# Folding the last layer's second layer-norm shift into the stored residual in the level-0 node phase, with the matching changes in the last node phase

A Trainium2 kernel in raw Bass, reviewed for correctness before it was run.

## The reference

~~~python
import numpy as np
import jax
import jax.numpy as jnp
def _softmax(x, axis=-1):
    return jax.nn.softmax(x, axis=axis)
def _gelu(x):
    return jax.nn.gelu(x, approximate=True)
def _silu(x):
    return jax.nn.silu(x)
def _sigmoid(x):
    return jax.nn.sigmoid(x)
def _layernorm(x, axis=-1, eps=1e-05):
    m = jnp.mean(x, axis=axis, keepdims=True)
    v = jnp.var(x, axis=axis, keepdims=True)
    return (x - m) / jnp.sqrt(v + eps)
def _scatter_add(tgt, idx, src, axis=0):
    return tgt.at[idx].add(src)
def _segment_sum(src, seg, n):
    return jax.ops.segment_sum(src, seg, n)
kernel_name = 'mk_gnn_preln_d2_gnn_r64_13b90e'
def setup_inputs(seed: int=0):
    np.random.seed(seed)
    _w = jnp.asarray
    def _rec_inputs():
        import jax
        import jax.numpy as jnp
        _gk = jax.random.key(seed)
        x = -0.000202 + 1 * jax.random.normal(jax.random.fold_in(_gk, 1), (50000, 128), jnp.float32)
        src = jax.random.randint(jax.random.fold_in(_gk, 2), (25000,), 0, 50000, jnp.int32)
        dst = jax.random.randint(jax.random.fold_in(_gk, 3), (25000,), 0, 50000, jnp.int32)
        _o = jnp.argsort(dst, stable=True)
        src = src[_o]
        dst = dst[_o]
        edge_attr_16 = jax.random.uniform(jax.random.fold_in(_gk, 12), (25000, 16), jnp.float32, 0.0, 1)
        return (x, src, dst, edge_attr_16)
    x, src, dst, edge_attr_16 = _rec_inputs()
    def _L0_gnn_setup():
        import jax, jax.numpy as jnp
        import numpy as np
        N, E = (50000, 12500)
        F_IN, D, H, FE = (128, 32, 4, 16)
        ALPHA = 0.2
        key = jax.random.key(seed)
        k1, k2, k3, k4, k5 = jax.random.split(key, 5)
        h = jax.random.normal(k1, (N, F_IN), dtype=jnp.float32)
        edge_index = jax.random.randint(k2, (2, E), 0, N, dtype=jnp.int64)
        edge_attr = jax.random.uniform(k3, (E, FE), dtype=jnp.float32)
        W = jax.random.normal(k4, (F_IN, H * D), dtype=jnp.float32) * 0.1
        a = jax.random.normal(k5, (H, 2 * D + FE), dtype=jnp.float32) * 0.1
        return {'h': h, 'edge_attr': edge_attr, 'W': W, 'a': a, 'edge_index': edge_index}
    _L0_gnn_all = _L0_gnn_setup()
    _L0_gnn_in = {k: v for k, v in _L0_gnn_all.items() if k in ('W', 'a')}
    del _L0_gnn_all
    def _L1_gnn_setup():
        import jax, jax.numpy as jnp
        import numpy as np
        N, E, D, H, L = (50000, 12500, 128, 8, 3)
        HD = D // H
        def _layernorm(h, gamma, beta, eps=1e-05):
            mu = h.mean(-1, keepdims=True)
            var = ((h - mu) ** 2).mean(-1, keepdims=True)
            return (h - mu) * jax.lax.rsqrt(var + eps) * gamma + beta
        def _forward(x, src, dst, Wemb, Wq, bq, Wk, bk, Wv, bv, Wo, bo, ln1_g, ln1_b, W1, b1, W2, b2, ln2_g, ln2_b):
            n = x.shape[0]
            scale = np.float32(np.sqrt(HD))
            h = x @ Wemb
            for l in range(L):
                Q = (h @ Wq[l] + bq[l]).reshape(n, H, HD)
                K = (h @ Wk[l] + bk[l]).reshape(n, H, HD)
                V = (h @ Wv[l] + bv[l]).reshape(n, H, HD)
                score = jnp.einsum('ehd,ehd->eh', K[src], Q[dst]) / scale
                score = jnp.exp(jnp.clip(score, -5.0, 5.0))
                wV = jax.ops.segment_sum(V[src] * score[:, :, None], dst, num_segments=n)
                z = jax.ops.segment_sum(score, dst, num_segments=n)
                attn = (wV / (z[:, :, None] + 1e-06)).reshape(n, D)
                h = _layernorm(h + attn @ Wo[l] + bo[l], ln1_g[l], ln1_b[l])
                ffn = jax.nn.relu(h @ W1[l] + b1[l]) @ W2[l] + b2[l]
                h = _layernorm(h + ffn, ln2_g[l], ln2_b[l])
            return h
        key = jax.random.key(seed)
        ks = jax.random.split(key, 16)
        s = 1.0 / np.sqrt(D)
        g = lambda k, shape, sc: jax.random.normal(k, shape, jnp.float32) * sc
        return {'x': g(ks[0], (N, D), 1.0), 'src': jax.random.randint(ks[1], (E,), 0, N, jnp.int32), 'dst': jax.random.randint(ks[2], (E,), 0, N, jnp.int32), 'Wemb': g(ks[3], (D, D), s), 'Wq': g(ks[4], (L, D, D), s), 'bq': jnp.zeros((L, D), jnp.float32), 'Wk': g(ks[5], (L, D, D), s), 'bk': jnp.zeros((L, D), jnp.float32), 'Wv': g(ks[6], (L, D, D), s), 'bv': jnp.zeros((L, D), jnp.float32), 'Wo': g(ks[7], (L, D, D), s), 'bo': jnp.zeros((L, D), jnp.float32), 'ln1_g': jnp.ones((L, D), jnp.float32), 'ln1_b': jnp.zeros((L, D), jnp.float32), 'W1': g(ks[8], (L, D, 2 * D), s), 'b1': jnp.zeros((L, 2 * D), jnp.float32), 'W2': g(ks[9], (L, 2 * D, D), 1.0 / np.sqrt(2 * D)), 'b2': jnp.zeros((L, D), jnp.float32), 'ln2_g': jnp.ones((L, D), jnp.float32), 'ln2_b': jnp.zeros((L, D), jnp.float32)}
    _L1_gnn_all = _L1_gnn_setup()
    _L1_gnn_in = {k: v for k, v in _L1_gnn_all.items() if k in ('Wemb', 'Wq', 'bq', 'Wk', 'bk', 'Wv', 'bv', 'Wo', 'bo', 'ln1_g', 'ln1_b', 'W1', 'b1', 'W2', 'b2', 'ln2_g', 'ln2_b')}
    del _L1_gnn_all
    return {'x': x, 'src': src, 'dst': dst, 'edge_attr_16': edge_attr_16, 'L0_gnn_W': _L0_gnn_in['W'], 'L0_gnn_a': _L0_gnn_in['a'], 'L1_gnn_Wemb': _L1_gnn_in['Wemb'], 'L1_gnn_Wq': _L1_gnn_in['Wq'], 'L1_gnn_bq': _L1_gnn_in['bq'], 'L1_gnn_Wk': _L1_gnn_in['Wk'], 'L1_gnn_bk': _L1_gnn_in['bk'], 'L1_gnn_Wv': _L1_gnn_in['Wv'], 'L1_gnn_bv': _L1_gnn_in['bv'], 'L1_gnn_Wo': _L1_gnn_in['Wo'], 'L1_gnn_bo': _L1_gnn_in['bo'], 'L1_gnn_ln1_g': _L1_gnn_in['ln1_g'], 'L1_gnn_ln1_b': _L1_gnn_in['ln1_b'], 'L1_gnn_W1': _L1_gnn_in['W1'], 'L1_gnn_b1': _L1_gnn_in['b1'], 'L1_gnn_W2': _L1_gnn_in['W2'], 'L1_gnn_b2': _L1_gnn_in['b2'], 'L1_gnn_ln2_g': _L1_gnn_in['ln2_g'], 'L1_gnn_ln2_b': _L1_gnn_in['ln2_b']}
def reference(x, src, dst, edge_attr_16, L0_gnn_W, L0_gnn_a, L1_gnn_Wemb, L1_gnn_Wq, L1_gnn_bq, L1_gnn_Wk, L1_gnn_bk, L1_gnn_Wv, L1_gnn_bv, L1_gnn_Wo, L1_gnn_bo, L1_gnn_ln1_g, L1_gnn_ln1_b, L1_gnn_W1, L1_gnn_b1, L1_gnn_W2, L1_gnn_b2, L1_gnn_ln2_g, L1_gnn_ln2_b):
    import jax
    import jax.numpy as jnp
    def _L0_gnn_ref(h, edge_attr, W, a, edge_index):
        import jax, jax.numpy as jnp
        import numpy as np
        N, E = (50000, 12500)
        F_IN, D, H, FE = (128, 32, 4, 16)
        ALPHA = 0.2
        src = edge_index[0]
        dst = edge_index[1]
        Wh = (h @ W).reshape(N, H, D)
        Wh_i = Wh[src]
        Wh_j = Wh[dst]
        a_i, a_j, a_e = (a[:, :D], a[:, D:2 * D], a[:, 2 * D:])
        e = jnp.einsum('ehd,hd->eh', Wh_i, a_i) + jnp.einsum('ehd,hd->eh', Wh_j, a_j) + jnp.einsum('ef,hf->eh', edge_attr, a_e)
        e = jnp.where(e > 0, e, ALPHA * e)
        attention = jax.nn.softmax(e, axis=1)
        msg = attention[:, :, None] * Wh_j
        h_prime = jax.ops.segment_sum(msg, src, num_segments=N)
        out = h_prime.reshape(N, H * D)
        return jax.nn.elu(out)
    def _L1_gnn_ref(x, src, dst, Wemb, Wq, bq, Wk, bk, Wv, bv, Wo, bo, ln1_g, ln1_b, W1, b1, W2, b2, ln2_g, ln2_b):
        import jax, jax.numpy as jnp
        import numpy as np
        N, E, D, H, L = (50000, 12500, 128, 8, 3)
        HD = D // H
        def _layernorm(h, gamma, beta, eps=1e-05):
            mu = h.mean(-1, keepdims=True)
            var = ((h - mu) ** 2).mean(-1, keepdims=True)
            return (h - mu) * jax.lax.rsqrt(var + eps) * gamma + beta
        def _forward(x, src, dst, Wemb, Wq, bq, Wk, bk, Wv, bv, Wo, bo, ln1_g, ln1_b, W1, b1, W2, b2, ln2_g, ln2_b):
            n = x.shape[0]
            scale = np.float32(np.sqrt(HD))
            h = x @ Wemb
            for l in range(L):
                Q = (h @ Wq[l] + bq[l]).reshape(n, H, HD)
                K = (h @ Wk[l] + bk[l]).reshape(n, H, HD)
                V = (h @ Wv[l] + bv[l]).reshape(n, H, HD)
                score = jnp.einsum('ehd,ehd->eh', K[src], Q[dst]) / scale
                score = jnp.exp(jnp.clip(score, -5.0, 5.0))
                wV = jax.ops.segment_sum(V[src] * score[:, :, None], dst, num_segments=n)
                z = jax.ops.segment_sum(score, dst, num_segments=n)
                attn = (wV / (z[:, :, None] + 1e-06)).reshape(n, D)
                h = _layernorm(h + attn @ Wo[l] + bo[l], ln1_g[l], ln1_b[l])
                ffn = jax.nn.relu(h @ W1[l] + b1[l]) @ W2[l] + b2[l]
                h = _layernorm(h + ffn, ln2_g[l], ln2_b[l])
            return h
        return _forward(x, src, dst, Wemb, Wq, bq, Wk, bk, Wv, bv, Wo, bo, ln1_g, ln1_b, W1, b1, W2, b2, ln2_g, ln2_b)
    edge_index = jnp.stack([src, dst])
    h = jnp.maximum(_layernorm(x, axis=-1), 0.0)
    x = x + _L0_gnn_ref(h, edge_attr_16, L0_gnn_W, L0_gnn_a, edge_index)
    h = jnp.maximum(_layernorm(x, axis=-1), 0.0)
    x = x + _L1_gnn_ref(h, src, dst, L1_gnn_Wemb, L1_gnn_Wq, L1_gnn_bq, L1_gnn_Wk, L1_gnn_bk, L1_gnn_Wv, L1_gnn_bv, L1_gnn_Wo, L1_gnn_bo, L1_gnn_ln1_g, L1_gnn_ln1_b, L1_gnn_W1, L1_gnn_b1, L1_gnn_W2, L1_gnn_b2, L1_gnn_ln2_g, L1_gnn_ln2_b)
    return x
_drawn_inputs = setup_inputs
def setup_inputs(seed=0):
    import zlib
    import numpy as np
    out = dict(_drawn_inputs(seed))
    spreads = {'L1_gnn_bq': (0.0, 0.8),
     'L1_gnn_bk': (0.0, 0.8),
     'L1_gnn_bv': (0.0, 0.1),
     'L1_gnn_bo': (0.0, 0.1),
     'L1_gnn_ln1_g': (1.0, 0.2),
     'L1_gnn_ln1_b': (0.0, 0.1),
     'L1_gnn_b1': (0.0, 0.1),
     'L1_gnn_b2': (0.0, 0.1),
     'L1_gnn_ln2_g': (1.0, 0.2),
     'L1_gnn_ln2_b': (0.0, 0.1)}
    factors = {'edge_attr_16': 4.865}
    for name, (base, spread) in spreads.items():
        noise = np.random.default_rng([zlib.crc32(name.encode()), seed]).standard_normal(out[name].shape)
        drawn = base * np.exp(spread * noise) if base else spread * noise
        out[name] = jnp.asarray(drawn.astype(out[name].dtype))
    for name, factor in factors.items():
        out[name] = (out[name] * factor).astype(out[name].dtype)
    return out
~~~

## The kernel before

This version passed the check below.

Parts that the change does not touch are left out, as marked.

~~~python
from contextlib import ExitStack
import numpy as np
import concourse.bass as bass
from concourse import mybir
P = 128
TE = 2
TN = 4
TURN = 4
D = 128
H0, D0 = 4, 32
FE = 16
H1, D1 = 8, 16
MW = D + H1
LAYERS = 3
ALPHA = 0.2
LN_EPS = 1e-5
Z_EPS = 1e-6
CLIP = 5.0
EXP_AND_LN = "natural_log_exp_and_others"
SCALE = float(np.sqrt(D1))
ALU = mybir.AluOpType
ACT = mybir.ActivationFunctionType
AX = mybir.AxisListType
# ... lines 24 to 27 left out
class Step:
# ... lines 29 to 40 left out
    def landed(self, n=16):
        return (self.pair + (self.layer * self.steps // 2 + 1)) * n
    def landed_before(self, n=16):
        return (self.pair + self.layer * self.steps // 2) * n
    def landed_two_before(self, n=16):
# ... lines 46 to 52 left out
def last_step(steps, layer):
    return Step((steps - 1) // TURN, (steps - 1) % TURN, steps, layer)
def run_steps(engine, steps, stages, layer=0):
    least, most = min(a for a, _ in stages), max(a for a, _ in stages)
    first, last = -most, steps - least
# ... lines 58 to 73 left out
class Core:
    def __init__(self, nc, ctx):
        self.nc, self.ctx, self.kept = nc, ctx, {}
    def sb(self, name, shape, dt=F32):
        if name not in self.kept:
            self.kept[name] = self.ctx.enter_context(self.nc.sbuf_tensor(name, shape, dt))
        return self.kept[name]
    def sem(self, name):
        if name not in self.kept:
            self.kept[name] = self.ctx.enter_context(self.nc.semaphore(name))
# ... lines 84 to 96 left out
def held(core, engine, *counts):
    kept = [core.count(engine, n, v) for n, v in enumerate(counts)]
    engine.wait_ge(core.sem("consts_made"), 5)
    return kept
def over_tiles(row, tiles):
    return row.unsqueeze(1).to_broadcast([P, tiles, row.shape[-1]])
def over_lanes(heads, width):
    return heads.unsqueeze(len(heads.shape)).to_broadcast([*heads.shape, width])
def setup_phase(core, w, trash_row, zero_width, zero_parts):
# ... lines 106 to 149 left out
    with nc.Block() as block:
        @block.scalar
        def _(act):
            act.wait_ge(dve_made, 1)
            for c in range(zero_parts.shape[0]):
                act.dma_start(zero_parts[c], zeros[:, 0:zero_parts.shape[-1]]).then_inc(core.sem("zeroed_0"), 16)
        @block.sync
        def _(sp):
# ... lines 158 to 162 left out
        def _(pool):
            nc.gpsimd.memset(ident[:], 0.0).then_inc(pool_made, 1)
            nc.gpsimd.memset(later[:], 1.0).then_inc(pool_made, 1)
            pool.wait_ge(pool_made, 2)
            nc.gpsimd.affine_select(out=ident[:], in_=ident[:], compare_op=ALU.not_equal, fill=1.0, base=0,
                                    pattern=[[-1, P]], channel_multiplier=1).then_inc(pool_made, 1)
            nc.gpsimd.affine_select(out=later[:], in_=later[:], compare_op=ALU.is_gt, fill=0.0, base=0,
                                    pattern=[[1, P]], channel_multiplier=-1).then_inc(pool_made, 1)
            nc.gpsimd.iota(trash_i[:], [[0, 1]], base=trash_row, channel_multiplier=1).then_inc(pool_made, 1)
        @block.vector
        def _(dve):
# ... lines 174 to 232 left out
def refine_root(core, nc, dve, st, prefix, var, guess, rs, stage):
    guessed, refined = core.sem(f"{prefix}_guessed"), core.sem(f"{prefix}_refined")
    square, off, shifted = (core.sb(f"{prefix}_{n}", [P, var.shape[-1]]) for n in ("square", "off", "shifted"))
    if stage == 0:
        nc.vector.tensor_scalar(shifted[:], var, LN_EPS, None, ALU.add).then_inc(core.sem(f"{prefix}_var_shifted"), 1)
    elif stage == 1:
        dve.wait_ge(guessed, st.done())
        nc.vector.tensor_tensor(square[:], guess[:], guess[:], ALU.mult).then_inc(refined, 1)
    elif stage == 2:
        dve.wait_ge(core.sem(f"{prefix}_var_shifted"), st.done())
        dve.wait_ge(refined, st.done(3) - 2)
        nc.vector.scalar_tensor_tensor(out=off[:], in0=square[:], scalar=-0.5, in1=shifted[:], op0=ALU.mult,
# ... lines 245 to 249 left out
def match_edges(core, nc, dve, st, prefix, ids, rows, match):
    for t in range(TE):
        nc.vector.tensor_scalar(match[:, st.slot, t], rows[:, st.slot, t * P:(t + 1) * P],
                                ids[:, st.place, t:t + 1], None, ALU.is_equal).then_inc(core.sem(f"{prefix}_matched"), 1)
def count_later(core, nc, dve, st, prefix, match):
    later, others = core.sb("later", [P, P]), core.sb("pick_others", [P, TE])
    scratch = core.sb("pick_scratch", [P, TE, P])
    dve.wait_ge(core.sem(f"{prefix}_matched"), st.done(TE))
    if not st.first:
        dve.wait_ge(core.sem(f"{prefix}_chained"), st.done(3) - 3)
    for t in range(TE):
        nc.vector.tensor_tensor_reduce(out=scratch[:, t], in0=match[:, st.slot, t], in1=later[:], scale=1.0, scalar=0.0,
                                       op0=ALU.mult, op1=ALU.add, accum_out=others[:, t:t + 1]
                                       ).then_inc(core.sem(f"{prefix}_counted"), 1)
def pick_targets(core, nc, dve, st, prefix, ids, target):
    trash = core.sb("trash", [P, 1])
# ... lines 266 to 276 left out
    if st.place_reused:
        dve.wait_ge(core.sems(f"{prefix}_added")[st.slot], st.landed_two_before(16 * TE))
    nc.vector.tensor_scalar(target[:, st.place], moved[:], trash[:, 0:1], None, ALU.add).then_inc(picked, 1)
def gather_and_add(core, nc, pool, steps, layer, prefix, lag, source, table, zeroed, zero_parts, ends, rows_in,
                   users, sums, target):
# ... lines 282 to 285 left out
    def gather(st, t):
# ... lines 287 to 292 left out
        for c in (t, TE + t):
            nc.gpsimd.indirect_dma_start(
                rows_in[:, k, c], None, source, bass.IndirectOffsetOnAxis(ap=ends[:, k, c:c + 1].bitcast(U32), axis=0)
            ).then_inc(gathered[k], 16)
    def add(st, t):
        k = st.slot
        if t == 0:
# ... lines 300 to 308 left out
        nc.gpsimd.indirect_dma_start(
            table, bass.IndirectOffsetOnAxis(ap=target[:, st.place, t:t + 1].bitcast(U32), axis=0), sums[:, st.place, t], None,
            compute_op=ALU.add).then_inc(added[k], 16)
    stages = []
    for t in range(TE):
# ... lines 314 to 318 left out
def l0_edge_phase(core, w, steps, x, table, zero_parts, to_zero):
# ... lines 320 to 348 left out
    with nc.Block() as block:
        @block.sync
        def _(sp):
            zeroed = core.sem("zeroed_1")
            def load(st):
                if st.place_reused:
                    used, previous = held(core, sp, st.place_landed_before(16 * 2 * TE), st.turn_before())
                    sp.wait_ge(gathered[st.place], used)
                    sp.wait_ge(cast, previous)
                sp.dma_start(ends[:, st.place], w["ends"][st.index]).then_inc(ends_landed[st.place], 16)
            def load_rows(st):
                k = st.slot
                if st.reused:
                    before, = held(core, sp, st.before(TE))
                    sp.wait_ge(matched, before)
                sp.dma_start(equal_rows[:, k], w["src_rows"][st.index].partition_broadcast(P)).then_inc(rows_landed[k], 16)
                if st.reused:
                    before, = held(core, sp, st.before())
                    sp.wait_ge(projected, before)
                sp.dma_start(attr[0:FE, k], w["attr_T"][:, bass.ds(st.index * (TE * P), TE * P)]).then_inc(attr_landed[k], 16)
            def zero(st):
                sp.dma_start(to_zero[st.index], zeros[:]).then_inc(zeroed, 16)
            run_steps(sp, steps, [(2, load), (0, load_rows), (0, zero)])
        @block.gpsimd
# ... lines 373 to 376 left out
        def _(dve):
# ... lines 378 to 394 left out
            def normalise(st):
                k = st.slot
                dve.wait_ge(core.sem("e0_refined"), st.done(3))
                if st.reused:
                    dve.wait_ge(turned, st.before())
# ... lines 400 to 419 left out
            def sum_heads(st):
                dve.wait_ge(exped, st.done())
                nc.vector.tensor_reduce(total[:], grown[:, st.slot], AX.X, ALU.add).then_inc(chain, 1)
            def invert(st):
                dve.wait_ge(chain, st.done(5) - 2)
# ... lines 425 to 434 left out
            refinements = [lambda st, n=n: refine(n, st) for n in range(4)]
            run_steps(dve, steps, [
                (0, statistics), (-2, leak), (0, moments), (-2, find_top), (0, refinements[0]), (-2, centre),
                (-2, find_matches), (0, refinements[1]), (-2, sum_heads), (0, refinements[2]), (-2, invert),
# ... lines 439 to 441 left out
        def _(act):
# ... lines 443 to 457 left out
            def sums_out(st):
                act.wait_ge(merged, st.done())
                if st.place_reused:
                    act.wait_ge(added[st.slot], st.landed_two_before(16 * TE))
                nc.scalar.copy(sums[:, st.place], ps_m(st.slot)).then_inc(summed, 1)
            run_steps(act, steps, [(0, root), (-2, exp), (-1, logits), (0, relu_turned), (-2, sums_out)])
        @block.tensor
        def _(pe):
            def turn(st):
                k = st.slot
                pe.wait_ge(normed, st.done(2 * TE))
                if st.reused:
                    pe.wait_ge(relued, st.before())
                for c in range(2 * TE):
                    mm = nc.tensor.transpose(ps_t(k)[:, c * P:(c + 1) * P], n_in[:, k, c], ident[:])
                mm.then_inc(turned, 1)
            def project(st):
                k = st.slot
                pe.wait_ge(relued, st.done())
                pe.wait_ge(attr_landed[k], st.landed())
                if st.reused:
                    pe.wait_ge(weighed, st.before())
                    pe.wait_ge(logits_out, st.before())
                for t in range(TE):
                    nc.tensor.matmul(ps_w(k)[:, t, 0:D + H0], x_t[:, k, (TE + t) * P:(TE + t + 1) * P], w0[:],
                                     start=True, stop=False)
                    nc.tensor.matmul(ps_w(k)[:, t, D:D + H0], x_t[:, k, t * P:(t + 1) * P], wi[:],
                                     start=False, stop=False)
                    mm = nc.tensor.matmul(ps_w(k)[:, t, D:D + H0], attr[:, k, t * P:(t + 1) * P], ae[:],
                                          start=False, stop=True)
                mm.then_inc(projected, 1)
            def merge(st):
                k = st.slot
                pe.wait_ge(weighed, st.done())
                pe.wait_ge(matched, st.done(TE))
                if st.reused:
                    pe.wait_ge(summed, st.before())
                for t in range(TE):
                    mm = nc.tensor.matmul(ps_m(k)[:, t], match[:, k, t], msg[:, k, t], start=True, stop=True)
                mm.then_inc(merged, 1)
            run_steps(pe, steps, [(0, turn), (-2, merge), (0, project)])
def l0_node_phase(core, w, steps, x, table, x1_table, h_table):
    nc, psum = core.nc, core.psum
    ident, wemb, ones = core.sb("ident", [P, P]), core.sb("wemb", [P, D]), core.sb("ones", [P, P], BF16)
    bo_row = core.sb("bias_b", [P, LAYERS * 5 * D], BF16)[:, 3 * D:4 * D]
    node = lambda name: core.sb(name, [P, 2, TN, D])
    o_in, x_in, low, e_low, high = node("n_a"), node("n_b"), node("n_c"), node("n_d"), node("n_e")
    x1, n1, n1t, h_out, lift = node("n_f"), node("n_g"), node("n_h"), node("n_i"), node("n_j")
    stats, mv = core.sb("n_stats", [P, TN, 6]), core.sb("n_mv", [P, 2, TN, 2])
    guess, rs = core.sb("n_guess", [P, TN]), core.sb("n_rs", [P, TN])
    ps_t = lambda k: psum[:, k].rearrange("p (t n) -> p t n", t=TN)
    ps_h = lambda k: psum[:, 2 + k].rearrange("p (t n) -> p t n", t=TN)
    per_step = lambda t: t[0:steps * TN * P, :].rearrange("(s p j) d -> s p j d", p=P, j=TN)
    o_landed, x_landed = core.sems("n0_o_landed"), core.sems("n0_x_landed")
    x1_stored, h_stored = core.sems("n0_x1_stored"), core.sems("n0_h_stored")
    lowed, lifted, highed, exped, x1_made, stated, aggregated, normed, turned, relued, embedded, h_made = (
        core.sem("n0_" + n) for n in ("lowed", "lifted", "highed", "exped", "x1_made", "stated", "aggregated",
                                      "normed", "turned", "relued", "embedded", "h_made"))
    with nc.Block() as block:
        @block.sync
        def _(sp):
            def load(st):
                k = st.slot
                if st.reused:
                    before, = held(core, sp, st.before())
                    sp.wait_ge(highed, before)
                    sp.wait_ge(lowed, before)
                    sp.wait_ge(lifted, before)
                sp.dma_start(o_in[:, k], per_step(table)[st.index]).then_inc(o_landed[k], 16)
                sp.dma_start(x_in[:, k], per_step(x)[st.index]).then_inc(x_landed[k], 16)
            def store(st):
                k = st.slot
                ready, = held(core, sp, st.done())
                sp.wait_ge(x1_made, ready)
                sp.dma_start(per_step(x1_table)[st.index], x1[:, k]).then_inc(x1_stored[k], 16)
            def store_h(st):
                k = st.slot
                ready, = held(core, sp, st.done())
                sp.wait_ge(h_made, ready)
                sp.dma_start(per_step(h_table)[st.index], h_out[:, k]).then_inc(h_stored[k], 16)
            run_steps(sp, steps, [(-3, store_h), (0, store), (4, load)])
            end = last_step(steps, 0)
            for k in range(2):
                sp.wait_ge(x1_stored[k], end.landed())
                sp.wait_ge(h_stored[k], end.landed())
        @block.vector
        def _(dve):
            def add(st):
                k = st.slot
                dve.wait_ge(exped, st.done())
                dve.wait_ge(highed, st.done())
                if st.reused:
                    dve.wait_ge(normed, st.before(TN))
                    dve.wait_ge(x1_stored[k], st.landed_before())
                nc.vector.scalar_tensor_tensor(out=x1[:, k], in0=e_low[:, k], scalar=-1.0, in1=high[:, k],
                                               op0=ALU.add, op1=ALU.add).then_inc(x1_made, 1)
            def statistics(st):
                k = st.slot
                dve.wait_ge(x1_made, st.done())
                for j in range(TN):
                    nc.vector.bn_stats(stats[:, j], x1[:, k, j]).then_inc(stated, 1)
            def moments(st):
                k = st.slot
                all_stated, = held(core, dve, st.done(TN))
                dve.wait_ge(stated, all_stated)
                for j in range(TN):
                    nc.vector.bn_aggr(mv[:, k, j], stats[:, j]).then_inc(aggregated, 1)
            def normalise(st):
                k = st.slot
                dve.wait_ge(core.sem("n0_refined"), st.done(3))
                if st.reused:
                    dve.wait_ge(turned, st.before())
                for j in range(TN):
                    nc.vector.tensor_scalar(n1[:, k, j], x1[:, k, j], mv[:, k, j, 0:1], rs[:, j:j + 1],
                                            ALU.subtract, ALU.mult).then_inc(normed, 1)
            def refine(stage, st):
                if stage == 0:
                    dve.wait_ge(aggregated, st.done(TN))
                refine_root(core, nc, dve, st, "n0", mv[:, st.slot, :, 1], guess, rs, stage)
            refinements = [lambda st, n=n: refine(n, st) for n in range(4)]
            run_steps(dve, steps, [(-1, refinements[0]), (-1, refinements[1]), (0, add), (-1, refinements[2]),
                                   (0, statistics), (-1, refinements[3]), (0, moments), (-1, normalise)])
        @block.gpsimd
        def _(pool):
            def residual(st):
                k = st.slot
                pool.wait_ge(lifted, st.done())
                pool.wait_ge(x_landed[k], st.landed())
                if st.reused:
                    pool.wait_ge(x1_made, st.before())
                nc.gpsimd.tensor_tensor(high[:, k], lift[:, k], x_in[:, k], ALU.add).then_inc(highed, 1)
            run_steps(pool, steps, [(2, residual)])
        @block.scalar
        def _(act):
            act.preload_act_table_set(EXP_AND_LN)
            def split(st):
                k = st.slot
                act.wait_ge(o_landed[k], st.landed())
                if st.reused:
                    act.wait_ge(exped, st.before())
                    act.wait_ge(highed, st.before())
                nc.scalar.activation(low[:, k], o_in[:, k], ACT.Relu, scale=-1.0).then_inc(lowed, 1)
                nc.scalar.activation(lift[:, k], o_in[:, k], ACT.Relu).then_inc(lifted, 1)
                act.wait_ge(lowed, st.done())
                if st.reused:
                    act.wait_ge(x1_made, st.before())
                nc.scalar.activation(e_low[:, k], low[:, k], ACT.Exp, scale=-1.0).then_inc(exped, 1)
            def root(st):
                act.wait_ge(aggregated, st.done(TN))
                guess_root(core, nc, act, st, "n0", mv[:, st.slot, :, 1], guess)
            def relu_turned(st):
                act.wait_ge(turned, st.done())
                if st.reused:
                    act.wait_ge(embedded, st.before())
                nc.scalar.activation(n1t[:, st.slot], ps_t(st.slot), ACT.Relu).then_inc(relued, 1)
            def h_ready(st):
                act.wait_ge(embedded, st.done())
                if st.reused:
                    act.wait_ge(h_stored[st.slot], st.landed_before())
                nc.scalar.copy(h_out[:, st.slot], ps_h(st.slot)).then_inc(h_made, 1)
            run_steps(act, steps, [(0, root), (2, split), (-1, relu_turned), (-2, h_ready)])
        @block.tensor
        def _(pe):
            def turn(st):
                k = st.slot
                pe.wait_ge(normed, st.done(TN))
                if st.reused:
                    pe.wait_ge(relued, st.before())
                for j in range(TN):
                    mm = nc.tensor.transpose(ps_t(k)[:, j], n1[:, k, j], ident[:])
                mm.then_inc(turned, 1)
            def embed(st):
                k = st.slot
                pe.wait_ge(relued, st.done())
                if st.reused:
                    pe.wait_ge(h_made, st.before())
                nc.tensor.matmul(ps_h(k), ones[:], over_tiles(bo_row, TN), start=True, stop=False)
                for j in range(TN):
                    mm = nc.tensor.matmul(ps_h(k)[:, j], n1t[:, k, j], wemb[:], start=False, stop=(j == TN - 1))
                mm.then_inc(embedded, 1)
            run_steps(pe, steps, [(-1, turn), (-2, embed)])
def l1_edge_phase(core, w, steps, layer, h_table, table, to_zero):
    nc, psum = core.nc, core.psum
# ... lines 641 to 657 left out
    (cast, turned, turned_out, queried, projected, q_out, matched, picked, multiplied, scored, clip_done, exped, weighed,
     merged, summed) = (core.sem("e1_" + n) for n in
                        ("cast", "turned", "turned_out", "queried", "projected", "q_out", "matched", "picked",
                         "multiplied", "scored", "clipped", "exped", "weighed", "merged", "summed"))
    with nc.Block() as block:
        @block.sync
        def _(sp):
            zeroed = core.sem(f"zeroed_{layer + 2}")
            def load(st):
                if st.place_reused:
                    used, previous = held(core, sp, st.place_landed_before(16 * 2 * TE), st.turn_before())
                    sp.wait_ge(gathered[st.place], used)
                    sp.wait_ge(cast, previous)
                sp.dma_start(ends[:, st.place], w["ends"][st.index]).then_inc(ends_landed[st.place], 16)
            def load_rows(st):
                k = st.slot
                if st.reused:
                    before, = held(core, sp, st.before(TE))
                    sp.wait_ge(matched, before)
                sp.dma_start(equal_rows[:, k], w["dst_rows"][st.index].partition_broadcast(P)).then_inc(rows_landed[k], 16)
            def zero(st):
                sp.dma_start(to_zero[st.index], core.sb("zeros", [P, to_zero.shape[-1]])[:]).then_inc(zeroed, 16)
            run_steps(sp, steps, [(2, load), (0, load_rows)] + [(0, zero)] * (to_zero is not None), layer)
        @block.gpsimd
        def _(pool):
            gather_and_add(core, nc, pool, steps, layer, "e1", 3, h_table, table,
                           core.sem(f"zeroed_{layer + 1}"), steps, ends, h_in, ("e1_turned", 1),
                           sums, target)
        @block.vector
        def _(dve):
            def message(st):
# ... lines 689 to 702 left out
                nc.vector.tensor_reduce(score[:], prod[:].rearrange("p t (h d) -> p t h d", h=H1), AX.X,
                                        ALU.add).then_inc(scored, 1)
                dve.wait_ge(scored, st.done())
                nc.vector.tensor_scalar(clipped[:, k], score[:], CLIP * SCALE, -CLIP * SCALE, ALU.min,
# ... lines 707 to 739 left out
        def _(pe):
# ... lines 741 to 758 left out
            def project(st):
                k = st.slot
                pe.wait_ge(turned_out, st.done())
                if st.reused:
                    pe.wait_ge(weighed, st.before())
                    pe.wait_ge(q_out, st.before())
                nc.tensor.matmul(ps_q(k), ones[:], over_tiles(bias[:, 2 * D:3 * D], TE), start=True, stop=False)
                for t in range(TE):
                    mm = nc.tensor.matmul(ps_q(k)[:, t], h_t[:, k, (TE + t) * P:(TE + t + 1) * P], wkvq[:, 2 * D:],
                                          start=False, stop=(t == TE - 1))
                mm.then_inc(queried, 1)
                nc.tensor.matmul(ps_kv(k), ones[:], over_tiles(bias[:, 0:2 * D], TE), start=True, stop=False)
                for t in range(TE):
                    mm = nc.tensor.matmul(ps_kv(k)[:, t], h_t[:, k, t * P:(t + 1) * P], wkvq[:, 0:2 * D],
                                          start=False, stop=(t == TE - 1))
                mm.then_inc(projected, 1)
            run_steps(pe, steps, [(0, turn), (0, project), (-1, merge)], layer)
def l1_node_phase(core, w, steps, layer, table, h_table, x1_table, out):
    nc, psum = core.nc, core.psum
# ... lines 778 to 781 left out
    b1col = core.sb("b1_col", [P, LAYERS, 2])[:, layer]
    g1rows, g2rows, b2rows = (core.sb(f"{n}_rows", [P, LAYERS, D])[:, layer] for n in ("ln1_g", "ln2_g", "ln2_b"))
    bias = core.sb("bias_b", [P, LAYERS * 5 * D], BF16)[:].rearrange("p (l n) -> p l n", l=LAYERS)[:, layer]
    last = layer == LAYERS - 1
    node = lambda name: core.sb(name, [P, 2, TN, D])
    h_in, att, att_t, r1, n1, n1t = node("n_a"), node("n_b"), node("n_c"), node("n_d"), node("n_e"), node("n_f")
    n2, h_out, x1_in, h1, r2 = node("n_g"), node("n_h"), node("n_i"), node("n_j"), node("n_k")
    agg = core.sb("agg", [P, 2, TN, MW])
    hidden = core.sb("hidden", [P, 2, 2, TN * P])
# ... lines 791 to 801 left out
    ps_f = lambda k: by_tile(6 + k)
    per_step = lambda t: t[0:steps * TN * P, :].rearrange("(s p j) d -> s p j d", p=P, j=TN)
    agg_landed, h_landed, x1_landed = core.sems("n1_agg_landed"), core.sems("n1_h_landed"), core.sems("n1_x1_landed")
    stored = core.sems("n1_stored")
    (z_made, rz_made, att_made, att_turned, att_out, o_made, r_made, stated, aggregated, rooted, inverted, normed,
     n1_turned, n1_out, up, relued, ffn_made, carried, r2_made, stated2, aggregated2, rooted2, inverted2, shifted2, normed2, scaled,
     h_made) = (core.sem("n1_" + n) for n in
                ("z_made", "rz_made", "att_made", "att_turned", "att_out", "o_made", "r_made", "stated",
                 "aggregated", "rooted", "inverted", "normed", "n1_turned", "n1_out", "up", "relued", "ffn_made",
                 "carried", "r2_made", "stated2", "aggregated2", "rooted2", "inverted2", "shifted2", "normed2", "scaled", "h_made"))
    with nc.Block() as block:
        @block.sync
        def _(sp):
            def load(st):
                k = st.slot
                if st.reused:
                    before, = held(core, sp, st.before())
                    sp.wait_ge(att_made, before)
                sp.dma_start(agg[:, k], per_step(table)[st.index]).then_inc(agg_landed[k], 16)
            def load_h(st):
                k = st.slot
                if st.reused:
                    before, = held(core, sp, st.before())
                    sp.wait_ge(r_made, before)
                sp.dma_start(h_in[:, k], per_step(h_table)[st.index]).then_inc(h_landed[k], 16)
            def store(st):
                k = st.slot
                ready, = held(core, sp, st.done())
                sp.wait_ge(h_made, ready)
                if not last:
                    sp.dma_start(per_step(h_table)[st.index], h_out[:, k]).then_inc(stored[k], 16)
                elif isinstance(st.index, int) and (st.index + 1) * TN * P > out.shape[0]:
                    rows = out.shape[0] - st.index * TN * P
                    sp.dma_start(out[st.index * TN * P:, :].rearrange("(p j) d -> p j d", j=TN),
                                 h_out[0:rows // TN, k]).then_inc(stored[k], 16)
                else:
                    whole = out[0:out.shape[0] // (TN * P) * (TN * P), :]
                    sp.dma_start(whole.rearrange("(s p j) d -> s p j d", p=P, j=TN)[st.index],
                                 h_out[:, k]).then_inc(stored[k], 16)
            def load_x1(st):
                k = st.slot
                if not (isinstance(st.pair, int) and st.pair == 0):
                    before, = held(core, sp, st.before())
                    sp.wait_ge(h_made, before)
                sp.dma_start(x1_in[:, k], per_step(x1_table)[st.index]).then_inc(x1_landed[k], 16)
            run_steps(sp, steps, [(3, load), (2, load_h), (-5, store)] + [(-3, load_x1)] * last, layer)
            end = last_step(steps, layer)
            for k in range(2):
                sp.wait_ge(stored[k], end.landed())
        @block.gpsimd
        def _(pool):
            def attend(st):
                k = st.slot
                pool.wait_ge(agg_landed[k], st.landed())
                pool.wait_ge(rz_made, st.done())
                if st.reused:
                    pool.wait_ge(att_turned, st.before())
                nc.gpsimd.tensor_tensor(att[:, k].rearrange("p j (h d) -> p j h d", h=H1),
                                        agg[:, k, :, 0:D].rearrange("p j (h d) -> p j h d", h=H1),
                                        over_lanes(rz[:, k], D1), ALU.mult).then_inc(att_made, 1)
            def carry(st):
                k = st.slot
                pool.wait_ge(normed, st.done(TN))
                if st.reused:
                    pool.wait_ge(r2_made, st.before())
                nc.gpsimd.tensor_tensor(h1[:, k], n1[:, k], over_tiles(g1rows, TN), ALU.mult).then_inc(carried, 1)
            def finish(st):
                k = st.slot
                pool.wait_ge(normed2, st.done(TN))
                if st.reused:
                    pool.wait_ge(stored[k], st.landed_before())
                nc.gpsimd.tensor_tensor(h_out[:, k], n2[:, k], over_tiles(g2rows, TN), ALU.mult).then_inc(scaled, 1)
                pool.wait_ge(scaled, st.done())
                nc.gpsimd.tensor_tensor(h_out[:, k], h_out[:, k], over_tiles(b2rows, TN), ALU.add).then_inc(
                    scaled if last else h_made, 1)
            def finish_last(st):
                k = st.slot
                pool.wait_ge(normed2, st.done(TN))
                if st.reused:
                    pool.wait_ge(stored[k], st.landed_before())
                base = st.index * 2 + layer * steps
                nc.gpsimd.tensor_tensor(h_out[:, k], n2[:, k], over_tiles(g2rows, TN), ALU.mult).then_inc(scaled, 1)
                pool.wait_ge(scaled, base + 1)
                nc.gpsimd.tensor_tensor(h_out[:, k], h_out[:, k], over_tiles(b2rows, TN), ALU.add).then_inc(scaled, 1)
                pool.wait_ge(scaled, base + 2)
                pool.wait_ge(x1_landed[k], (st.pair + 1) * 16)
                nc.gpsimd.tensor_tensor(h_out[:, k], h_out[:, k], x1_in[:, k], ALU.add).then_inc(h_made, 1)
            run_steps(pool, steps, [(-1, carry), (2, attend), (-4, finish_last if last else finish)], layer)
        @block.vector
        def _(dve):
            def add1(st):
                k = st.slot
                dve.wait_ge(o_made, st.done())
                dve.wait_ge(h_landed[k], st.landed())
                if st.reused:
                    dve.wait_ge(normed, st.before(TN))
                nc.vector.tensor_tensor(r1[:, k], ps_o(k), h_in[:, k], ALU.add).then_inc(r_made, 1)
            def add2(st):
                k = st.slot
                dve.wait_ge(ffn_made, st.done())
                dve.wait_ge(carried, st.done())
                if st.reused:
                    dve.wait_ge(normed2, st.before(TN))
                nc.vector.tensor_tensor(r2[:, k], ps_f(k), h1[:, k], ALU.add).then_inc(r2_made, 1)
            def statistics1(st):
                dve.wait_ge(r_made, st.done())
                for j in range(TN):
                    nc.vector.bn_stats(stats[:, j], r1[:, st.slot, j]).then_inc(stated, 1)
            def statistics2(st):
                dve.wait_ge(r2_made, st.done())
                for j in range(TN):
                    nc.vector.bn_stats(stats2[:, j], r2[:, st.slot, j]).then_inc(stated2, 1)
            def moments1(st):
                all_stated, = held(core, dve, st.done(TN))
                dve.wait_ge(stated, all_stated)
                for j in range(TN):
                    nc.vector.bn_aggr(mv[:, st.slot, j], stats[:, j]).then_inc(aggregated, 1)
            def moments2(st):
                if not st.first:
                    all_stated, used = held(core, dve, st.done(TN), st.done() - 1)
                    dve.wait_ge(shifted2, used)
                else:
                    all_stated, = held(core, dve, st.done(TN))
                dve.wait_ge(stated2, all_stated)
                for j in range(TN):
                    nc.vector.bn_aggr(mv2[:, st.slot, j], stats2[:, j]).then_inc(aggregated2, 1)
            def weights(st):
                dve.wait_ge(agg_landed[st.slot], st.landed())
                if not st.first:
                    dve.wait_ge(rz_made, st.done() - 1)
                nc.vector.tensor_scalar(z[:], agg[:, st.slot, :, D:], Z_EPS, None, ALU.add).then_inc(z_made, 1)
            def invert1(st):
                dve.wait_ge(rooted, st.done())
# ... lines 935 to 953 left out
            def normalise(st):
# ... lines 955 to 960 left out
                for j in range(TN):
                    nc.vector.tensor_scalar(n1[:, k, j], r1[:, k, j], mv[:, k, j, 0:1], rs[:, j:j + 1],
                                            ALU.subtract, ALU.mult).then_inc(normed, 1)
            run_steps(dve, steps, [(0, add1), (-3, add2), (0, statistics1), (-3, statistics2), (0, moments1),
                                   (-3, moments2), (2, weights), (0, invert1), (-3, invert2), (2, invert_weights),
                                   (-3, shift), (0, normalise)], layer)
        @block.scalar
        def _(act):
# ... lines 969 to 995 left out
            def normalise2(st):
                k = st.slot
                act.wait_ge(shifted2, st.done())
                if st.reused:
                    act.wait_ge(h_made, st.before())
                for j in range(TN):
                    nc.scalar.activation(n2[:, k, j], r2[:, k, j], ACT.Identity, bias=shift2[:, k, j:j + 1],
                                         scale=rs2[:, k, j:j + 1]).then_inc(normed2, 1)
            run_steps(act, steps, [(-2, relu), (-1, n1_to_sbuf), (1, att_to_sbuf), (-4, normalise2), (0, root),
                                   (-3, root2)], layer)
        @block.tensor
# ... lines 1007 to 1050 left out
def build(nc, w, out):
# ... lines 1052 to 1054 left out
    scratch = lambda name, rows, cols: nc.dram_tensor(name, (rows, cols), F32).ap()
    sums0 = scratch("l0_sums", node_rows + P, D)
    zero_width = -(-(node_rows + P) * MW // (P * edge_steps))
    flat1 = [nc.dram_tensor(f"l1_sums_{l}", (edge_steps * P * zero_width,), F32).ap() for l in range(LAYERS)]
# ... lines 1059 to 1061 left out
    with ExitStack() as ctx:
        core = Core(nc, ctx)
        core.psum = ctx.enter_context(nc.psum_tensor("psum", [P, 8, 512], F32))
# ... lines 1065 to 1073 left out
def kernel(**inputs):
# ... lines 1075 to 1107 left out
    for name, v in arrays.items():
        v = _np.ascontiguousarray(v)
        given[f"in_{name}"] = v
        w[name] = nc.dram_tensor(f"in_{name}", v.shape, _mybir.dt.from_np(v.dtype), kind="ExternalInput").ap()
    out = nc.dram_tensor("out", (nodes, D), _mybir.dt.float32, kind="ExternalOutput").ap()
# ... lines 1113 to 1116 left out
~~~

## The change

The last layer ended with three dependent GpSimd passes per step: scale, shift, then add the stored residual. The shift is a constant row, so it can be added once to the residual when `l0_node_phase` writes `x1_table`. A new GpSimd stage `keep` writes `x1 + ln2_b` of the last layer into its own double buffer, and the store reads that buffer. `finish_last` then needs only the scale and one add, while the layer norm of level 0 still reads the unshifted `x1`.

~~~diff
--- before.py
+++ after.py
@@ -499,11 +499,13 @@
 def l0_node_phase(core, w, steps, x, table, x1_table, h_table):
     nc, psum = core.nc, core.psum
     ident, wemb, ones = core.sb("ident", [P, P]), core.sb("wemb", [P, D]), core.sb("ones", [P, P], BF16)
     bo_row = core.sb("bias_b", [P, LAYERS * 5 * D], BF16)[:, 3 * D:4 * D]
+    last_shift = core.sb("ln2_b_rows", [P, LAYERS, D])[:, LAYERS - 1]
     node = lambda name: core.sb(name, [P, 2, TN, D])
     o_in, x_in, low, e_low, high = node("n_a"), node("n_b"), node("n_c"), node("n_d"), node("n_e")
     x1, n1, n1t, h_out, lift = node("n_f"), node("n_g"), node("n_h"), node("n_i"), node("n_j")
+    kept, x1_kept = node("n_k"), core.sem("n0_x1_kept")
     stats, mv = core.sb("n_stats", [P, TN, 6]), core.sb("n_mv", [P, 2, TN, 2])
     guess, rs = core.sb("n_guess", [P, TN]), core.sb("n_rs", [P, TN])
     ps_t = lambda k: psum[:, k].rearrange("p (t n) -> p t n", t=TN)
     ps_h = lambda k: psum[:, 2 + k].rearrange("p (t n) -> p t n", t=TN)
@@ -527,10 +529,10 @@
                 sp.dma_start(x_in[:, k], per_step(x)[st.index]).then_inc(x_landed[k], 16)
             def store(st):
                 k = st.slot
                 ready, = held(core, sp, st.done())
-                sp.wait_ge(x1_made, ready)
-                sp.dma_start(per_step(x1_table)[st.index], x1[:, k]).then_inc(x1_stored[k], 16)
+                sp.wait_ge(x1_kept, ready)
+                sp.dma_start(per_step(x1_table)[st.index], kept[:, k]).then_inc(x1_stored[k], 16)
             def store_h(st):
                 k = st.slot
                 ready, = held(core, sp, st.done())
                 sp.wait_ge(h_made, ready)
@@ -547,9 +549,9 @@
                 dve.wait_ge(exped, st.done())
                 dve.wait_ge(highed, st.done())
                 if st.reused:
                     dve.wait_ge(normed, st.before(TN))
-                    dve.wait_ge(x1_stored[k], st.landed_before())
+                    dve.wait_ge(x1_kept, st.before())
                 nc.vector.scalar_tensor_tensor(out=x1[:, k], in0=e_low[:, k], scalar=-1.0, in1=high[:, k],
                                                op0=ALU.add, op1=ALU.add).then_inc(x1_made, 1)
             def statistics(st):
                 k = st.slot
@@ -585,9 +587,15 @@
                 pool.wait_ge(x_landed[k], st.landed())
                 if st.reused:
                     pool.wait_ge(x1_made, st.before())
                 nc.gpsimd.tensor_tensor(high[:, k], lift[:, k], x_in[:, k], ALU.add).then_inc(highed, 1)
-            run_steps(pool, steps, [(2, residual)])
+            def keep(st):
+                k = st.slot
+                pool.wait_ge(x1_made, st.done())
+                if st.reused:
+                    pool.wait_ge(x1_stored[k], st.landed_before())
+                nc.gpsimd.tensor_tensor(kept[:, k], x1[:, k], over_tiles(last_shift, TN), ALU.add).then_inc(x1_kept, 1)
+            run_steps(pool, steps, [(0, keep), (2, residual)])
         @block.scalar
         def _(act):
             act.preload_act_table_set(EXP_AND_LN)
             def split(st):
@@ -871,20 +879,16 @@
                 if st.reused:
                     pool.wait_ge(stored[k], st.landed_before())
                 nc.gpsimd.tensor_tensor(h_out[:, k], n2[:, k], over_tiles(g2rows, TN), ALU.mult).then_inc(scaled, 1)
                 pool.wait_ge(scaled, st.done())
-                nc.gpsimd.tensor_tensor(h_out[:, k], h_out[:, k], over_tiles(b2rows, TN), ALU.add).then_inc(
-                    scaled if last else h_made, 1)
+                nc.gpsimd.tensor_tensor(h_out[:, k], h_out[:, k], over_tiles(b2rows, TN), ALU.add).then_inc(h_made, 1)
             def finish_last(st):
                 k = st.slot
                 pool.wait_ge(normed2, st.done(TN))
                 if st.reused:
                     pool.wait_ge(stored[k], st.landed_before())
-                base = st.index * 2 + layer * steps
                 nc.gpsimd.tensor_tensor(h_out[:, k], n2[:, k], over_tiles(g2rows, TN), ALU.mult).then_inc(scaled, 1)
-                pool.wait_ge(scaled, base + 1)
-                nc.gpsimd.tensor_tensor(h_out[:, k], h_out[:, k], over_tiles(b2rows, TN), ALU.add).then_inc(scaled, 1)
-                pool.wait_ge(scaled, base + 2)
+                pool.wait_ge(scaled, st.done())
                 pool.wait_ge(x1_landed[k], (st.pair + 1) * 16)
                 nc.gpsimd.tensor_tensor(h_out[:, k], h_out[:, k], x1_in[:, k], ALU.add).then_inc(h_made, 1)
             run_steps(pool, steps, [(-1, carry), (2, attend), (-4, finish_last if last else finish)], layer)
         @block.vector
~~~

## The check

The check is the build for the chip, then a run in the instruction-level simulator with its race detector on. The run must end, and the outputs must be finite and agree with the reference within bounds. The ways it can end:

A. it passes
B. a data race: two accesses to the same memory (SBUF, PSUM or DRAM) that nothing orders, a PSUM bank conflict among them
C. a semaphore race: a wait that different increments can meet, or an increment or clear that is not ordered with a wait and can change what the wait sees
D. deadlock or hang: instructions wait on each other for ever, whether the build finds the cycle, the simulator stops, or the run times out
E. NaN or inf turns up in an output or on the way
F. wrong values: finite, but they differ from the reference by more than the check allows
G. a read of memory that was never written or still holds another tile's data, or an access out of bounds
H. the build refuses the kernel: no space, an operand or instruction that the hardware rules do not allow, or a check of the builder such as low-precision accumulation
I. the chip stops the program with an error

## The review, before the run

**Algebra.** The old output is `(n2*g2 + b2) + x1`, and the new one is `n2*g2 + (x1 + b2)`. Both use row `LAYERS - 1` of `ln2_b_rows`, the row that `b2rows` gave in the last layer. The difference is one fp32 reassociation. In the code shown, `x1_table` is read only by `load_x1`, which is staged only when `last`. Statistics and normalisation still read `x1`.

**`x1` (n_f).** DVE `add` writes it. Its readers are `bn_stats`, `normalise` and now Pool `keep`, and no longer a DMA. Reuse waits for `normed` at `st.before(TN)` and for `x1_kept` at `st.before()`. `moments` and the refinements sit between `bn_stats` and `normed`, so every reader is covered. `keep` reads after `pool.wait_ge(x1_made, st.done())`.

**`kept` (n_k).** Pool writes it and the SP store reads it after `sp.wait_ge(x1_kept, ready)`. Pool rewrites a slot only after `x1_stored[k]` reaches `st.landed_before()`. Two stores on one slot's semaphore therefore cannot be in flight together: store(i+2) needs keep(i+2), which needs store(i) landed. `n_k` has the same shape as `r2` in the layer phase, so no SBUF is added. The SP's closing waits on `x1_stored` drain it before the block ends.

**`high`.** `residual` still waits on `x1_made` before rewriting its slot.

**Deadlock.** Pool trip i runs keep(i), then residual(i+2).
- keep(i) needs add(i) and store(i-2).
- add(i) needs residual(i), from Pool trip i-2, and keep(i-2), from the same trip.
- store(i-2) is in SP trip i-2, behind load(i+1), which needs residual(i-1) from Pool trip i-3, and store_h(i-5), which needs ACT trip i-3.
- ACT trip i-3 runs split(i-1), which needs residual(i-3) from Pool trip i-5.

Every dependence points to an earlier trip or to an engine that is not waiting back. At the start, trips -2 and -1 run residual(0) and residual(1) before keep(0). Loads run four trips ahead, so add(0) can proceed. Pool's span grows to include trips through steps-1, so all steps get a `keep`. SP and ACT already mix offsets through `run_steps`.

**Counts.** `x1_kept` rises by one per step, from one engine in order, and all its waits use `done()` or `before()` at that rate. `scaled` gains one per step in layers 0 and 1, so it enters the last layer at 2*steps. The old base `st.index * 2 + layer * steps` confirms that. The last layer now adds one per step instead of two, so `pool.wait_ge(scaled, st.done())` means 2*steps + index + 1, which is exact. `finish` is never staged in the last layer, so its simplified `h_made` increment is safe.

**`finish_last`.** Scale writes `h_out`, and the `scaled` wait orders the in-place add. The `x1_landed` wait covers `x1_in`, and `h_made` releases `n2` and `x1_in`. The wait on `stored[k]` still guards `h_out`.

**Operands.** `over_tiles(last_shift, TN)` is [P, 4, 128], like `kept[:, k]` and `x1[:, k]`. It is the same broadcast form that GpSimd already uses with `b2rows`. Everything is fp32 in SBUF with no PSUM operand, so the rule that GpSimd has no PSUM access (the Trainium skill, "PSUM — Partial Sum Buffer") is kept. One more semaphore is no concern.

**Least trusted place.** `ln2_b_rows` is now read in the level-0 node phase, earlier than before, and its load lies in omitted setup lines. The SP code of the phases in between is shown and loads no weights. The layer phase reads these rows on Pool without its own wait. `wemb` is likewise read in this phase without a wait. Setup therefore almost certainly lands all constants before its block ends.

A 91%, B 3%, C 1%, D 2%, E 0.5%, F 1%, G 0.5%, H 1%, I 0%.

Forecast: A.

## The result

The version passed the check.

## Which parts matter

Each of these was run through the same check:

- the change without its part at lines 531 to 532 (from `sp.wait_ge(x1_made, ready)`) of the kernel before: failed with a data race ("RaceCondition: Single-core race (core 0) / WRITE(n_f) without proper synchronization with prior op READ(n_f) that updates n0_x1_stored_0 to 16, but this WRITE only waited on n0_x1_stored_0 >= 0. The prior op is SDMA packets on HWDGE queue of SP (qSPDynamicHW) engines 0,1,2,3,4,5,6,7,8,9,10,11,12,13,14,15 (#426 on engine 0). / Prior Instruction I-2618 :  SP DMACopy wait:S[n0_x1_made]>=1 out=[dt.float32@x1_table_set:[[512, 128], [1, 512]]] in=[dt.float32@n_f_set:[[1024, 128], [1, 512]]] queue=qSPDynamicHW mode=Copy oob_is_err=True cce_op=AluOpType.bypass s")
- the change without its part at lines 589 to 589 (from `run_steps(pool, steps, [(2, residual)])`) of the kernel before: deadlocked ("DeadlockException: Deadlock detected! / simulate(): machine quiescent with 32 timeline(s) still parked — deadlock: /   core 0 I-2618: parked on SemWait { wait: SyncWait { sync_type: semaphore, id: 142, ant_name: Some("n0_x1_kept"), wait_mode: sem_ge_imm, wait_value: Some(1), wait_reg: None }, receive_overhead_ns: 0 }")
- the change without its part at lines 875 to 886 (from `nc.gpsimd.tensor_tensor(h_out[:, k], h_out[:, k], over_tiles(b2rows, T`) of the kernel before: gave wrong values ("output 0 (50000, 128): relative error 6.930e-02 (under 2e-2 is asked for); farthest at (41628, 71): -1.2878261804580688 for -1.0074477195739746")

## Why

The change holds because each part that moves the shift has a matching part that guards it. Three runs with a part left out show what each does.

**The store and the buffer it reads.** DVE `add` rewrites a slot of `x1` once `normed` and `dve.wait_ge(x1_kept, st.before())` are met. It no longer waits for the store. That is safe because the store reads `kept[:, k]`, and the one new reader of `x1`, Pool's `keep`, is what raises `x1_kept`.

With lines 531 to 532 left as they were, the store still read `x1` while `add` had given up `x1_stored`. The run failed with "WRITE(n_f) without proper synchronization with prior op READ(n_f) that updates n0_x1_stored_0 to 16". So in this edit, dropping the `x1_stored` wait from `add` needs the move of the store to `kept`.

**The wait in `add`, taken alone.** Leaving this wait at `x1_stored` was not run. By the code it should be stricter but still safe, since a store first waits for `x1_kept`.

**The new buffer.** `keep` writes a slot of `kept` again only after `pool.wait_ge(x1_stored[k], st.landed_before())`. The store waits for `x1_kept` at `ready`. Without the first wait, `keep` could overwrite a slot that a DMA is still reading (not run).

**The new stage must be staged.** In code order, the first waiter is `store` in the sync block (`add` waits too, once a slot is reused), and the only increment of `x1_kept` stands later, in `keep` of the gpsimd block. With the part at line 589 left out, `keep` is neither defined nor staged, so nothing raises the semaphore. The run stopped with I-2618 parked on `n0_x1_kept` at `wait_value: Some(1)`.

With `(0, keep), (2, residual)`, Pool trip i runs keep(i) and then residual(i+2). keep(i) needs add(i), which needs residual(i) from Pool trip i-2 and keep(i-2). The first two residuals come before keep(0). No cycle forms, and the passing run agrees. How many other stage orders would also work was not run.

**The shift must be added once.** `x1_table` now holds `x1 + ln2_b` of the last layer, so `finish_last` must not add `b2rows`. With lines 875 to 886 left as they were, the shift went in twice and the relative error was 6.930e-02 against 2e-2. This size is plausible: the shift is drawn with spread 0.1, against an output that sums two terms of spread near one.

**Where the shift is added.** `statistics` and `normalise` still read the unshifted `x1`. Adding the shift in place before those reads would have put it into the level-0 layer norm (not run).

**The count on `scaled`.** Layers 0 and 1 raise it once per step, so the last layer starts at 2*steps. The old `base = st.index * 2 + layer * steps` says the same. Now the last layer also raises it once per step, so `st.done()` asks for 2*steps + index + 1.

Keeping the old base with one increment per step would ask for 2*steps + 3 at index 1. Only 2*steps + 2 would have been reached there, and Pool would wait for ever (not run).

**The constant row.** `ln2_b_rows` is now read in `l0_node_phase` with no wait of its own. Its load is in lines left out. The pass with the race detector on shows that it is ordered in this program, but not by which line.

Whether the change saves time is not shown.

## On a chip

The pass gives correctness in the simulator and says nothing of speed: one GpSimd pass per step has moved from the last node phase to the level-0 one, and no timing is shown. The Trainium skill, "GPSIMD Engine Reference", puts two-input elementwise work on GpSimd at about half VectorE's rate and on shared SBUF interfaces, so the gain has to be measured. No run on a chip is shown.

## The review in hindsight

The forecast was right. The deciding step was to list the readers of `x1` after the edit, "and now Pool `keep`, and no longer a DMA", and to match that list against the two reuse waits in `add`. The run that kept the old store failed on exactly that DMA read.

The count for `scaled` was worked out from the increments per step in layers 0 and 1, confirmed by the old `base` expression, and not assumed from the name `st.done()`. The algebra paragraph covered the third failure, because it followed the shift through both phases.

The place it trusted least, the early read of `ln2_b_rows`, rested on lines left out and on the analogy with `wemb`, and the passing run closed it. No real flaw shows. The review did not say what each part of the edit would break if it were missing, which is where the three runs are most telling.

## What to carry to other kernels

When a store is moved to a staging copy, list every reader of the old buffer again. Before the writer drops its wait on the DMA, check that the DMA no longer reads that buffer, that a wait of the writer covers the copy's read, and that the copy's own buffer is not rewritten while the DMA reads it.
When a constant is folded into stored data, find the consumer and remove its own addition in the same change, and check that other readers still get the unfolded value.
A new semaphore needs its producer in the engine's stage list, and a changed number of increments per step needs every wait on that semaphore counted again, with what earlier layers have already added.
